# A change to a kernel

A Trainium2 kernel in raw Bass. Each change is traced through the code before it is run; then its result is given, and at the end why.

## The inputs

The reference program's inputs, by name, type and shape:

~~~text
L0_attn_z: float32 [4, 1024, 256]
L0_attn_ln_scale: float32 [256]
L0_attn_ln_bias: float32 [256]
L0_attn_w_qkv: float32 [256, 768]
L0_attn_w_proj: float32 [256, 256]
L0_attn_b_proj: float32 [256]
L0_ffn_index_b: int32 [512]
L0_ffn_index_t: int32 [512]
L0_ffn_sw1: float32 [128, 256]
L0_ffn_sb1: float32 [128]
L0_ffn_sw2: float32 [128, 256]
L0_ffn_sb2: float32 [128]
L0_ffn_sw3: float32 [256, 128]
L0_ffn_sb3: float32 [256]
L0_ffn_s_ln_g: float32 [128]
L0_ffn_s_ln_b: float32 [128]
L0_ffn_sg_w: float32 [1, 256]
L0_ffn_sg_b: float32 [1]
L0_ffn_eg_w: float32 [8, 256]
L0_ffn_eg_b: float32 [8]
L0_ffn_exp_bias: float32 [8]
L0_ffn_ew1: float32 [8, 128, 256]
L0_ffn_eb1: float32 [8, 128]
L0_ffn_ew2: float32 [8, 128, 256]
L0_ffn_eb2: float32 [8, 128]
L0_ffn_ew3: float32 [8, 256, 128]
L0_ffn_eb3: float32 [8, 256]
L0_ffn_sel_ln_g: float32 [128]
L0_ffn_sel_ln_b: float32 [128]
~~~

## The kernel

This version passes the check below. Parts that the changes do not touch are left out, as marked.

~~~python
import struct
from contextlib import ExitStack
import concourse.bass as bass
from concourse import mybir
P = 128
B, N, D = 4, 1024, 256
H, HD = 16, 16
E, F = 8, 128
M = 512
NT = N // P
KD = D // P
EPS = 1e-5
GH = 4
G = H // GH
HALF = 512
NH = N // HALF
HU = G * NH
QT = HALF // P
KR = 3 * HD
KM = KR + 2
VS = HD + 1
VW = 32
MT = M // P
PRODUCTS = [(0, 0), (1, 0), (0, 1), (2, 0), (1, 1), (0, 2)]
STACK = [(par, r // 3 * 4, 64 * par + r % 3 * HD, k, q) for r, (k, q) in enumerate(PRODUCTS) for par in range(2)]
ONES = struct.unpack("<f", struct.pack("<HH", 0x3F80, 0x3F80))[0]
SL = HU * NT
NS = B * SL
LEAD = 12
SLOTS = NS + LEAD + 3
# ... lines 31 to 45 left out
D_AT = (43, 51, 14, 19)
ROWS = 16 * (1 + GH)
def ring_order():
# ... lines 49 to 51 left out
        w, tau = divmod(t, SL)
# ... lines 53 to 68 left out
    last = B - 1
# ... lines 70 to 76 left out
RING = [item for t in range(-1, SLOTS + 1) for item in RING_AT[t]]
R_INDEX = {item: i for i, item in enumerate(RING)}
# ... lines 79 to 81 left out
    return key[0] in BY_ACT or key[0] in ADDED and key[1] < B - 1
# ... lines 83 to 97 left out
def build(nc, x, ln_params, w_q, w_k, w_v, w_proj, b_proj, index_b, index_t, sw12, sb12, sw3, sb3,
# ... lines 99 to 107 left out
    with ExitStack() as ctx:
        def sb(name, shape, dt=f32):
            return ctx.enter_context(nc.sbuf_tensor(name, shape, dt))
        def sem(name):
            return ctx.enter_context(nc.semaphore(name))
        x_sb = sb("x_sb", [P, NT, D])
        zn = sb("zn", [P, NT, D])
        zT = sb("zT", [P, KD, N])
        yT = sb("yT", [P, KD, N])
        x1 = sb("x1", [P, NT, D])
        hid = sb("hid", [P, NT, D])
        yA = sb("yA", [P, KD, N])
        sums = sb("sums", [P, NH, HALF])
        total = sb("total", [P, NH, GH * HALF // P])
        over = sb("over", [P, NH, GH * HALF // P])
        act = sb("act", [P, NT, F])
        qkf = sb("qkf", [P, N])
        resid = sb("resid", [P, N])
        parts = sb("parts", [P, 2, 3, N], bf16)
        qp = sb("qp", [P, NH, H, HALF], bf16)
        kp = sb("kp", [P, H, N], bf16)
        vaug = sb("vaug", [P, 2, NT, VS * H + VW - VS + 1])
        prob = sb("prob", [P, 2, GH, HALF])
        oT = sb("oT", [P, 2, HALF])
        wq = sb("wq", [P, KD, D])
        wk = sb("wk", [P, KD, D])
        wv = sb("wv", [P, KD, D])
        wp = sb("wp", [P, KD, D])
        w12 = sb("w12", [P, KD, 2 * F])
        w3 = sb("w3", [P, 1, D])
        wg = sb("wg", [P, KD, 1 + E])
# ... lines 139 to 145 left out
        lnp = sb("lnp", [P, 2, KD])
        hln = sb("hln", [P, 4])
        mhalf = sb("mhalf", [P, NT])
        ident = sb("ident", [P, P])
        iota = sb("iota", [P, E])
        iotai = sb("iotai", [P, E], i32)
        mx = sb("mx", [P, 2, GH * QT * 2])
        nm = sb("nm", [P, 2, GH * QT])
        mp = sb("mp", [GH * QT, 2, 2, P], bf16)
# ... lines 155 to 178 left out
        ohT = qkf[0:E, 0:M]
        ohTb = qkf[:, M:M + M // 2].bitcast(bf16)
        pickb = resid[:, HALF:N].bitcast(bf16).rearrange("p (e n) -> p e n", e=E)
        xg, xgn = (yA[:, i, :].rearrange("p (t d) -> p t d", d=D) for i in range(2))
        pick = qkf[0:E, :].rearrange("p (e n) -> p e n", e=E)
# ... lines 184 to 189 stand in the diff
        kflat = kp[:, :, :].rearrange("p h n -> p (h n)").bitcast(f32)
        we12 = kflat[:, 0:KD * E * 2 * F].rearrange("p (k e f) -> p k e f", k=KD, e=E)
        we3 = kflat[:, KD * E * 2 * F:KD * E * 2 * F + E * D].rearrange("p (e d) -> p e d", e=E)
        mout = resid[:, 0:D]
        fixed = resid[0:2, 0:HALF].bitcast(bf16)
# ... lines 195 to 200 stand in the diff
        s_fixed = sem("fixed_rows_filled")
        s_scale0 = sem("first_scale")
        s_zhalf = sem("first_half_normalized")
        s_k0 = sem("first_keys_stacked")
        s_q0 = sem("first_queries_stacked")
# ... lines 206 to 215 left out
        r_full = sem("ring_filled")
# ... lines 217 to 234 left out
        s_mrow = [sem("maxima_rows_even"), sem("maxima_rows_odd")]
        s_av = sem("value_product_step")
        s_oT = sem("output_evacuated")
        s_total = [sem("sums_spread_first_half"), sem("sums_spread_second_half")]
        s_over = [sem("reciprocals_stored_first_half"), sem("reciprocals_stored_second_half")]
# ... lines 240 to 245 stand in the diff
        s_hc = sem("hidden_chain")
        s_res = sem("result_ready")
        s_x1st = sem("x1_stored")
        s_out = sem("out_stored")
        s_idx = sem("index_steps")
# ... lines 251 to 270 left out
        def expert_bank(i):
            return sbuf2[1][:, i * HALF:(i + 1) * HALF].rearrange("p (t d) -> p t d", t=2)
        def routing(e):
            return sbuf2[0][:, e % 2 * HALF:(e % 2 + 1) * HALF]
# ... lines 275 to 280 left out
        const_loads = [
            (bproj[:, :], b_proj.partition_broadcast(P)),
            (wp[:, :, :], w_proj.rearrange("(k p) n -> p k n", p=P)),
# ... lines 284 to 296 left out
        PACK = [16 * len(STACK), 16 * len(STACK) * NH]
# ... lines 298 to 305 left out
        def _(sp):
            def load_x(b):
                sp.dma_start(x_sb[:, :, :], x_tiles[b, :, :, :]).then_inc(s_xin, 16)
            def pack_step(b, c, i):
                for n in range(3 * i, 3 * i + 3):
                    if n in (0, len(STACK)):
                        sp.wait_ge(s_third, 2 * KD * b + c + (n > 0) + 1)
                        if b > 0:
                            sp.wait_ge(s_av, SL * (b - 1) + (SL // 2 if c < 2 else SL))
                    par, plane, row, k, q = STACK[n if n < len(STACK) else (n - len(STACK)) // NH]
                    rows, h0, src = slice(row, row + HD), c // 2 * 8 + plane, slice(par * 64, par * 64 + 64)
                    if n < len(STACK):
                        sp.dma_start(kp[rows, h0:h0 + 4, :], parts[src, 0, k, :]).then_inc(s_pack[0], 16)
                    else:
                        qh = n % NH
                        sp.dma_start(qp[rows, qh, h0:h0 + 4, :],
                                     parts[src, 1, q, qh * HALF:(qh + 1) * HALF]).then_inc(s_pack[1], 16)
            def result_rows(u):
# ... lines 324 to 339 stand in the diff
                sp.wait_ge(s_recip, u + 1)
                sp.dma_start(over_dram[u, :].rearrange("(p n) -> p n", p=P), over[:, u % NH, :]).then_inc(s_over[u % NH], 16)
            def reciprocals_in(u):
                b, g, qh = u // HU, u % HU // NH, u % NH
                n = 4 * b + 2 * (g // 2) + qh
                row = GH * HD * (g % 2)
                sp.wait_ge(s_over[qh], 16 * (u // NH + 1))
                if g % 2 == 0 and n >= 2:
                    sp.wait_ge(s_div, n - 1)
                sp.dma_start(sums[row:row + GH * HD, qh, :],
                             over_dram[u, :].rearrange("(i o n) -> i o n", i=GH, o=1).to_broadcast([GH, HD, HALF]))\
                  .then_inc(s_rows[qh], 16)
            sp.dma_start(x_sb[:, 0:4, :], x_tiles[0, :, 0:4, :]).then_inc(s_xhalf, 16)
            sp.dma_start(x_sb[:, 4:8, :], x_tiles[0, :, 4:8, :]).then_inc(s_xin, 16)
            for dst, src in first_loads:
                sp.dma_start(dst, src).then_inc(s_first, 16)
            sp.wait_ge(s_src, 1)
            for par in range(2):
                for h in (0, 8):
                    first = plane_of(h, 1)
                    sp.dma_start(kp[64 * par + KR:64 * par + KM, first:first + 4, :],
                                 fixed[:, :].rearrange("p (o n) -> p o n", o=1).to_broadcast([2, 4, N]))                      .then_inc(s_fixed, 16)
            sp.dma_start(idx_in[:, 0, :], index_b.rearrange("(p c) -> p c", p=P)).then_inc(s_idxin, 16)
            sp.dma_start(idx_in[:, 1, :], index_t.rearrange("(p c) -> p c", p=P)).then_inc(s_idxin, 16)
            for dst, src in const_loads:
                sp.dma_start(dst, src).then_inc(s_const, 16)
            sp.wait_ge(s_part, 2)
            for part in range(2):
                if part == 1:
                    sp.wait_ge(s_second, 1)
                for par, plane, row, k, q in LARGEST:
                    if k == part:
                        sp.dma_start(kp[row:row + HD, plane:plane + 4, :], parts[par * 64:par * 64 + 64, 0, k, :])\
                          .then_inc(s_k0, 16)
            sp.wait_ge(s_part, 4)
            for part in range(2):
                if part == 1:
                    sp.wait_ge(s_second, 2)
                for par, plane, row, k, q in LARGEST:
                    if par == 1 and q == part:
                        sp.dma_start(qp[row:row + HD, 0, plane:plane + 4, :],
                                     parts[par * 64:par * 64 + 64, 1, q, 0:HALF]).then_inc(s_q0, 16)
            sp.wait_ge(s_third, 1)
            for par, plane, row, k, q in REST:
                sp.dma_start(kp[row:row + HD, plane:plane + 4, :], parts[par * 64:par * 64 + 64, 0, k, :])\
                  .then_inc(s_pack[0], 16)
            sp.wait_ge(s_third, 2)
            for par, plane, row, k, q in REST:
                sp.dma_start(qp[row:row + HD, 0, plane:plane + 4, :], parts[par * 64:par * 64 + 64, 1, q, 0:HALF])\
                  .then_inc(s_pack[1], 16)
            for par, plane, row, k, q in STACK:
                sp.dma_start(qp[row:row + HD, 1, plane:plane + 4, :], parts[par * 64:par * 64 + 64, 1, q, HALF:N])\
# ... lines 392 to 395 left out
            for t in range(SLOTS):
                w, tau = divmod(t, SL)
                if tau in MT_AT and 0 <= t // 8 - 1 < B * HU:
                    u = t // 8 - 1
                    g, qh = u % HU // NH, u % NH
                    sp.wait_ge(rv_free, TAKEN["mt", u][1] + 1)
                    first = plane_of(g * GH, 1)
                    for par in range(2):
                        for j in range(2):
                            row = 64 * par + KR + j
                            sp.dma_start(qp[row:row + 1, qh, first:first + 2, :],
                                         mp[GH // 2 * QT * par:GH // 2 * QT * (par + 1), u % 2, j, :])\
# ... lines 408 to 414 stand in the diff
                    if t == first + 4 and u < B * HU - 1:
                        reciprocals_in(u)
                if w < B and 12 <= tau < 24:
                    pack_step(w, 2, tau - 12)
                if w + 1 < B and 46 <= tau < 58:
# ... lines 420 to 426 left out
                if 1 <= w < B and tau == 32:
                    sp.wait_ge(s_x1, w)
                    sp.dma_start(x1_tiles[w - 1, :, :, :], x1[:, :, :]).then_inc(s_x1st, 16)
                if tau == 33 and w + 2 < B:
                    if w == 0:
                        sp.wait_ge(s_norm["z"], 2)
                    load_x(w + 2)
# ... lines 434 to 439 stand in the diff
                if w == B and tau == 11:
                    sp.wait_ge(s_res, B - 1)
                    sp.dma_start(out_tiles[B - 2, :, :, :], hid[:, :, :]).then_inc(s_out, 16)
            last = B - 1
            sp.wait_ge(s_av, NS)
            sp.dma_start(we12, ew12.rearrange("(k p) e f -> p k e f", p=P)).then_inc(s_we, 16)
            sp.dma_start(we3, ew3).then_inc(s_we, 16)
            for i in range(2):
                sp.wait_ge(s_x1, B + i)
                sp.dma_start(x1_tiles[last, :, 4 * i:4 * i + 4, :], x1[:, 4 * i:4 * i + 4, :]).then_inc(s_x1st, 16)
            sp.wait_ge(s_res, B)
            sp.dma_start(out_tiles[last, :, :, :], hid[:, :, :]).then_inc(s_out, 16)
# ... lines 452 to 455 left out
        def _(pool):
            nc.gpsimd.memset(mhalf[:, :], -0.5).then_inc(s_half, 1)
            nc.gpsimd.memset(ident[:, :], 0.0)
            nc.gpsimd.iota(iotai[:, :], pattern=[[1, E]], base=0, channel_multiplier=0).then_inc(s_iota, 1)
            pool.wait_ge(s_iota, 1)
            nc.gpsimd.affine_select(out=ident[:, :], in_=ident[:, :], compare_op=ALU.not_equal, fill=1.0,
# ... lines 462 to 465 left out
            nc.gpsimd.memset(vaug[:, :, :, 0:VS * H].rearrange("p a t (h c) -> p (a t) h c", c=VS)[:, :, :, HD:VS],
# ... lines 467 to 474 left out
            def rstd_of(k, n, t0, T, a):
                pool.wait_ge(s_mean[k], n + 1)
                step(nc.gpsimd.tensor_scalar(lv[k][:, t0:t0 + T], mv[k][:, t0:t0 + T, 1], 1.0, EPS, ALU.mult, ALU.add))
                nc.gpsimd.tensor_tensor(rstd[k][:, a, t0:t0 + T], lv[k][:, t0:t0 + T], mhalf[:, 0:T], ALU.pow)\
                    .then_inc(s_rstd[k], 1)
            def mean_of(k, n, a, width):
                half = st6[k == "z"]
                mean0, sq0, mean1, sq1 = half[:, :, 1], half[:, :, 2], half[:, :, 4], half[:, :, 5]
# ... lines 483 to 486 left out
                nc.gpsimd.tensor_scalar(neg[k][:, a, :], sum_m[:, :], -0.5, 0.0, ALU.mult, ALU.add)
                nc.gpsimd.tensor_scalar(sum_q[:, :], sum_q[:, :], 1.0 / width, 0.0, ALU.mult, ALU.add)
                step(nc.gpsimd.tensor_tensor(dif_q[:, :], dif_m[:, :], dif_m[:, :], ALU.mult))
                step(nc.gpsimd.tensor_scalar(dif_q[:, :], dif_q[:, :], 0.25, 0.0, ALU.mult, ALU.add))
                nc.gpsimd.tensor_tensor(mv[k][:, :, 1], sum_q[:, :], dif_q[:, :], ALU.add).then_inc(s_mean[k], 1)
            def neg_of(k, a):
                step(nc.gpsimd.tensor_scalar(neg[k][:, a, :], mv[k][:, :, 0], -1.0, 0.0, ALU.mult, ALU.add))
            def scaled(dst, src, k, a, scale, width):
                for t in range(NT):
                    ins = nc.gpsimd.tensor_scalar(dst[:, t, 0:width], src[:, t, 0:width], neg[k][:, a, t:t + 1],
                                                  scale[:, t:t + 1], ALU.add, ALU.mult)
                return ins
            def z_chain(b):
# ... lines 500 to 509 left out
                if b >= 3:
                    pool.wait_ge(r_full, R_INDEX["x", b - 3, 3] + 1)
                scaled(zn, x_sb, "z", a, r12, D).then_inc(s_norm["z"], 1)
            def z_with_bias(b):
# ... lines 514 to 518 left out
                scaled(x1, x_sb, "z", a, rstd["z"][:, a, :], D).then_inc(s_zs, 1)
                pool.wait_ge(s_zs, b + 1)
                nc.gpsimd.tensor_tensor(x1[:, :, :], x1[:, :, :],
                                        bproj[:, :].rearrange("p (o d) -> p o d", o=1).to_broadcast([P, NT, D]),
                                        ALU.add).then_inc(s_zb, 1)
            def add(kind, b, i):
# ... lines 525 to 527 left out
                t = slice(2 * i, 2 * i + 2)
                if kind == "p":
                    nc.gpsimd.tensor_tensor(x1[:, t, :], x1[:, t, :], zn[:, t, :], ALU.add).then_inc(s_added[kind], 1)
                else:
                    nc.gpsimd.tensor_tensor(hid[:, t, :], hid[:, t, :], {"h": b12, "w": b3}[kind][:, :]
                                            .rearrange("p (o d) -> p o d", o=1).to_broadcast([P, 2, D]),
                                            ALU.add).then_inc(s_added[kind], 1)
            def over_sums(b, kk, qh):
                u = HU * b + (2 * kk + 1) * NH + qh
                cols = slice(qh * HALF, (qh + 1) * HALF)
                pool.wait_ge(s_rows[qh], ROWS * (u // NH + 1))
                nc.gpsimd.tensor_tensor(yA[:, kk, cols], yA[:, kk, cols], sums[:, qh, :], ALU.mult).then_inc(s_div, 1)
            def residual(b, c):
                n = 2 * KD * b + c
# ... lines 542 to 545 left out
            def split(b, c):
                n = 2 * KD * b + c
                pool.wait_ge(s_resid, n + 1)
                nc.gpsimd.tensor_scalar(parts[:, c % 2, 1, :], resid[:, :], 1.0, 0.0, ALU.mult, ALU.add)\
# ... lines 550 to 559 left out
            step(nc.gpsimd.tensor_scalar(lv2[:, :], mv["z"][:, :, 1], 1.0 + EPS, EPS * EPS, ALU.mult, ALU.add))
# ... lines 561 to 566 left out
            for t in range(SLOTS):
                w, tau = divmod(t, SL)
                if tau == (4 if w == 0 else 3) and w < B:
                    residual(w, 2)
                    split(w, 2)
                if tau == (11 if w == 0 else 4) and w + 1 < B:
                    z_chain(w + 1)
# ... lines 574 to 579 stand in the diff
                    pool.wait_ge(s_rstd["f"], w - 1)
                    scaled(hid, hid, "f", 0, rstd["f"][:, 0, :], D).then_inc(s_norm["f"], 1)
                    pool.wait_ge(s_norm["f"], w - 1)
                    nc.gpsimd.tensor_tensor(hid[:, :, :], hid[:, :, :], x1[:, :, :], ALU.add).then_inc(s_res, 1)
                if 1 <= w <= B and tau == (15 if w < B else 2):
                    z_with_bias(w - 1)
                if tau in D_AT:
                    kk, qh = divmod(D_AT.index(tau), NH)
                    if 0 <= w - kk and w - kk < B and (w, qh) != (B, 1):
                        over_sums(w - kk, kk, qh)
# ... lines 590 to 592 left out
                if 1 <= w < B and tau == 25:
# ... lines 594 to 596 left out
                    scaled(x1, x1, "y", 0, rstd["y"][:, 0, :], D).then_inc(s_norm["y"], 1)
                    pool.wait_ge(s_norm["y"], w)
                    nc.gpsimd.tensor_tensor(x1[:, :, :], x1[:, :, :], x_sb[:, :, :], ALU.add).then_inc(s_x1, 1)
                if w + 1 < B and tau == 35:
                    split(w + 1, 0)
                if 1 <= w < B and tau == 36:
# ... lines 603 to 605 left out
                    if w + 1 < B:
                        pool.wait_ge(r_full, R_INDEX["z", w + 1, 3] + 1)
                    scaled(zn, x1, "x", 0, rstd["x"][:, 0, :], D).then_inc(s_norm["x"], 1)
# ... lines 609 to 621 left out
            pool.wait_ge(s_third, 2 * KD * B)
            nc.gpsimd.memset(resid[:, HALF:N], 0.0)
# ... lines 624 to 632 left out
            pool.wait_ge(r_full, R_INDEX["p", B - 1, 3] + 1)
# ... lines 634 to 658 left out
        def _(sc):
            def take_r(*key):
                sc.wait_ge(r_full, R_INDEX[key] + 1)
# ... lines 662 to 667 left out
            def ring_item(key):
                kind, b = key[0], key[1]
                if kind == "z":
                    i = key[2]
                    if i == 0 and b == 1:
                        sc.wait_ge(s_lead, 4)
                    elif i == 0 and b > 1:
                        sc.wait_ge(r_full, R_INDEX["qk", b - 1, 3, 1] + 1)
                    evac_T(zT, key, i, lnp[:, 0, i // NH:i // NH + 1], lnp[:, 1, i // NH:i // NH + 1])
                elif kind == "qk":
                    c, h = key[2], key[3]
                    n = 2 * KD * b + c
                    half = slice(h * HALF, (h + 1) * HALF)
                    i = NH * (c - 2) + h
                    if n >= 2 and b == 0:
                        sc.wait_ge(s_lead, i + 1)
# ... lines 684 to 686 left out
                    if h == 0 and n >= 1:
                        sc.wait_ge(s_resid, n)
                    if h == 0 and n >= 2:
                        sc.wait_ge(s_third, n - 1)
                        sc.wait_ge(s_pack[c % 2], packed(c % 2, n // 2))
                        if n == 2:
                            sc.wait_ge(s_k0, K0)
                        if n == 3:
                            sc.wait_ge(s_q0, Q0)
                    nc.scalar.activation(qkf[:, half], src[:, :], ACT.Copy).then_inc(taken, 1)
                    sc.wait_ge(taken, count)
                    nc.scalar.activation(parts[:, c % 2, 0, half], qkf[:, half], ACT.Copy).then_inc(s_part, 1)
                elif kind == "v":
                    i = key[2]
                    src = take_r(*key)
                    if i == 0 and b >= 2:
                        sc.wait_ge(s_av, SL * (b - 1))
                    if i == 0 and b == 0:
                        sc.wait_ge(s_vset, 1)
# ... lines 706 to 710 left out
                elif kind == "u":
                    evac_T(yT, key, key[2], hln[:, 0:1], hln[:, 1:2])
                elif kind in ADDED:
                    src = take_r(*key)
                    if kind == "p" and key[2] == 0:
                        sc.wait_ge(r_full, R_INDEX["z", min(b + 2, B - 1), 3] + 1)
                    elif kind == "h" and key[2] == 0 and b > 0:
                        sc.wait_ge(s_out, 16 * b)
                    elif kind == "w" and key[2] == 0:
                        sc.wait_ge(s_hc, 4 * b + 4)
                    dst = zn if kind == "p" else hid
                    nc.scalar.activation(dst[:, 2 * key[2]:2 * key[2] + 2, :].rearrange("p t d -> p (t d)"), src[:, :],
# ... lines 723 to 726 left out
            sc.wait_ge(s_half, 1)
            nc.scalar.activation(ex2[:, 0, :], mhalf[:, 0:2], ACT.Exp)
            sc.wait_ge(s_first, C_FIRST)
# ... lines 730 to 732 left out
            for part in range(2):
                if part == 0:
                    sc.wait_ge(s_part, 4)
                else:
                    sc.wait_ge(s_second, 2)
                for par, plane, row, k, q in LARGEST:
                    if par == 0 and q == part:
                        nc.scalar.dma_start(qp[row:row + HD, 0, plane:plane + 4, :],
                                            parts[par * 64:par * 64 + 64, 1, q, 0:HALF]).then_inc(s_q0, 16)
                for i in range(2 * part, 2 * part + 2):
                    ring_item(("v", 0, i))
            sc.wait_ge(s_const, C_ALL)
            for t in range(SLOTS):
# ... lines 746 to 750 left out
                if t in QK_LEAD:
                    i = QK_LEAD.index(t)
                    ring_item(("qk", 0, 2 + i // NH, i % NH))
                for a in range(2):
                    if 0 <= e < NS:
                        if e >= 2 and a == 0:
                            sc.wait_ge(s_av, e - 1)
                        sc.wait_ge(s_full, 2 * e + a + 1)
                        nc.scalar.activation(prob[:, e % 2, 2 * a:2 * a + 2, :].rearrange("p g n -> p (g n)"),
                                             sbuf2[a][:, :], ACT.Exp, scale=0.25).then_inc(s_free, 1)
                if e % 8 == 0 and 0 < e <= NS:
                    u = e // 8 - 1
                    sc.wait_ge(s_av, 8 * u + 8)
                    if u >= NH:
                        sc.wait_ge(s_rows[u % NH], ROWS * (u // NH))
                    nc.scalar.activation(oT[:, u % 2, :], obank[:, :], ACT.Copy).then_inc(s_oT, 1)
                if 1 <= w < B and tau in (46, 48):
                    i = int(tau == 48)
# ... lines 769 to 779 stand in the diff
            for kk in range(KD):
                sc.wait_ge(s_tfull, kk + 1)
                nc.scalar.activation(zT[:, kk, 0:M], sbuf2[0][:, kk * M:(kk + 1) * M], ACT.Identity)\
                    .then_inc(s_tfree, 1)
            sc.wait_ge(rv_free, TAKEN["gate",][1] + 1)
            nc.scalar.activation(gexp[:, :, :], gate[:, :, :], ACT.Tanh, scale=0.5).then_inc(s_ge, 1)
            sc.wait_ge(rv_free, TAKEN["oh",][1] + 1)
            nc.scalar.activation(ohT, ohTb[0:E, :], ACT.Copy).then_inc(s_oh, 1)
            sc.wait_ge(rv_free, TAKEN["h", last, 3][1] + 1)
            tanh(2 * last, 0, NT)
            sc.wait_ge(rv_free, TAKEN["mh", 1][1] + 1)
            sc.wait_ge(r_full, R_INDEX["x", last, 3] + 1)
            nc.scalar.activation(mact[:, 0:MT, :], mhid[:, :, 0:F], ACT.Tanh, scale=0.5).then_inc(s_he, 1)
            sc.wait_ge(s_g, 8)
            nc.scalar.activation(ex2[:, :, :], sc2[:, :, :], ACT.Exp).then_inc(s_ge, 1)
            for i in range(2):
                sc.wait_ge(s_mef, i + 1)
                nc.scalar.activation(mact[:, MT + 2 * i:MT + 2 * i + 2, :], expert_bank(i)[:, :, 0:F], ACT.Tanh, scale=0.5)\
                    .then_inc(s_he, 1)
            def evac_hidden(dst, key, width, g):
                src = take_r(*key)
                nc.scalar.activation(dst, src[:, 0:width], ACT.Identity, scale=hln[:, g:g + 1], bias=hln[:, g + 1:g + 2])\
                    .then_inc(ra_free, 1)
            evac_hidden(eT[:, 0:2 * P], ("te", 0), 2 * P, 2)
            evac_hidden(gT, ("tg",), M, 0)
            for i in range(2):
                ring_item(("u", last, i))
            evac_hidden(eT[:, 2 * P:4 * P], ("te", 1), 2 * P, 2)
        @block.tensor
        def _(pe):
            def open_r(*key):
                i = R_INDEX[key]
                if i >= 3:
                    by_act, n = TAKEN[RING[i - 3]]
                    pe.wait_ge(ra_free if by_act else rv_free, n + 1)
                return ring[i % 3]
            def open_s(i):
# ... lines 817 to 820 left out
                return sbuf2[i % 2]
            def transpose_in(key, src, kk, h):
                dst = open_r(*key)
                for t in range(4):
                    ins = nc.tensor.transpose(dst[:, t * P:(t + 1) * P], src[:, 4 * h + t, kk * P:(kk + 1) * P],
                                              ident[:, :])
                ins.then_inc(r_full, 1)
            def project(key, src, i, w, kd):
                dst = open_r(*key)
                for t in range(2 * i, 2 * i + 2):
                    for k in range(kd):
                        ins = nc.tensor.matmul(dst[:, (t - 2 * i) * D:(t - 2 * i + 1) * D], src[:, k, t * P:(t + 1) * P],
                                               w[:, k, :], start=(k == 0), stop=(k == kd - 1))
                ins.then_inc(r_full, 1)
            def keys_or_queries(dst, c, h):
                w, mt = (wk, wq)[c % 2], c // 2
                for k in range(KD):
                    ins = nc.tensor.matmul(dst[:, :], w[:, k, mt * P:(mt + 1) * P], zT[:, k, h * HALF:(h + 1) * HALF],
                                           start=(k == 0), stop=(k == KD - 1))
                return ins
            def ring_item(key):
                kind, b = key[0], key[1]
                if kind == "z":
# ... lines 844 to 847 left out
                    transpose_in(key, zn, key[2] // NH, key[2] % NH)
                elif kind == "qk":
# ... lines 850 to 854 left out
                    keys_or_queries(open_r(*key), c, h).then_inc(r_full, 1)
                elif kind == "v":
                    if key[2] == 0:
                        pe.wait_ge(ra_free, TAKEN["z", b, 3][1] + 1)
                    project(key, zT, key[2], wv, KD)
# ... lines 860 to 867 stand in the diff
                        pe.wait_ge(s_norm["x"], b + 1)
                    if key[2] == 1 and b == B - 1:
                        pe.wait_ge(s_norm["x"], B + 1)
                    transpose_in(key, zn, key[2] // NH, key[2] % NH)
                elif kind == "h":
# ... lines 873 to 876 left out
                    project(key, yT, key[2], w12, KD)
                elif kind == "u":
# ... lines 879 to 881 left out
                elif kind == "w":
# ... lines 883 to 890 left out
            for t in range(SLOTS):
                e = t - LEAD
                def max_products(js):
                    u = t // 8
                    g, qh = u % HU // NH, u % NH
# ... lines 896 to 903 left out
                    if t == SL // HU and js[0] == 0:
                        pe.wait_ge(s_pack[1], packed(1, 1))
                    for j in js:
                        h, qt, kh = max_item(t, j)
                        rows, h = slice(64 * (h % 2), 64 * (h % 2) + KR), plane_of(g * GH + h, 0)
                        dst = open_r("max", t, j)
                        nc.tensor.matmul(dst[:, :], qp[rows, qh, h, qt * P:(qt + 1) * P],
                                         kp[rows, h, kh * HALF:(kh + 1) * HALF],
                                         start=True, stop=True).then_inc(r_full, 1)
                def scores(a):
                    u, kt = e // 8, e % 8
                    g, qh = u % HU // NH, u % NH
                    dst = open_s(2 * e + a)
# ... lines 917 to 921 left out
                    for plane in range(2):
                        h = plane_of(g * GH + 2 * a, plane)
                        for j in range(2):
                            rows = slice(64 * j, 64 * j + (KM if plane else KR))
                            ins = nc.tensor.matmul(dst[:, j * HALF:(j + 1) * HALF], kp[rows, h, kt * P:(kt + 1) * P],
                                                   qp[rows, qh, h, :], start=plane == 0, stop=plane == 1)
                    ins.then_inc(s_full, 1)
                def value_product(v):
                    u, kt = v // 8, v % 8
                    b, g = u // HU, u % HU // NH
                    if kt == 0 and u > 0:
                        pe.wait_ge(s_oT, u)
# ... lines 934 to 936 left out
                    for i in range(GH):
                        c0 = (g * GH + i) * VS
                        ins = nc.tensor.matmul(obank[i * VW:(i + 1) * VW, :], vaug[:, b % 2, kt, c0:c0 + VW],
                                               prob[:, v % 2, i, :], start=(kt == 0), stop=(kt == NT - 1))
                    ins.then_inc(s_av, 1)
                def items():
                    for key in RING_AT[t]:
                        if key[0] == "mt":
                            u = key[1]
                            dst = open_r("mt", u)
                            pe.wait_ge(s_nm, u + 1)
                            nc.tensor.transpose(dst[0:GH * QT, 0:P], nm[:, u % 2, :], ident[:, :]).then_inc(r_full, 1)
                        elif key[0] != "max":
# ... lines 950 to 959 left out
                if t in QK_LEAD:
                    i = QK_LEAD.index(t)
                    keys_or_queries(sbuf2[i // 2][:, i % 2 * HALF:(i % 2 + 1) * HALF], 2 + i // NH, i % NH)\
                        .then_inc(s_lead, 1)
                if t < NS:
                    max_products(range(2, 4))
# ... lines 966 to 973 stand in the diff
            for kk in range(KD):
                for t in range(MT):
                    ins = nc.tensor.transpose(sbuf2[0][:, kk * M + t * P:kk * M + (t + 1) * P],
                                              xgn[:, t, kk * P:(kk + 1) * P], ident[:, :])
                ins.then_inc(s_tfull, 1)
            ring_item(("h", last, 3))
            pe.wait_ge(s_tfree, KD)
            dst = open_r("gate")
            for c in range(MT):
                for k in range(KD):
                    ins = nc.tensor.matmul(dst[:, c * 16:c * 16 + 1 + E], zT[:, k, c * P:(c + 1) * P], wg[:, k, :],
                                           start=(k == 0), stop=(k == KD - 1))
            ins.then_inc(r_full, 1)
            for i in range(MT // 2):
                project(("mh", i), zT, i, w12, KD)
            pe.wait_ge(s_g, 6)
            dst = open_r("oh")
            for c in range(MT):
                ins = nc.tensor.transpose(dst[0:E, c * P:(c + 1) * P], onehot[:, c, :], ident[:, :])
            ins.then_inc(r_full, 1)
# ... lines 994 to 999 left out
            def open_tiles(i, bias):
                for t in range(2):
                    m = slice((2 * i + t) * P, (2 * i + t + 1) * P)
                    nc.tensor.matmul(expert_bank(i)[:, t, :], ohT[:, m], bias[:, :], start=(t == 0), stop=False,
                                     skip_group_check=True)
            def add_tiles(i, lhs, w, stop):
                for t in range(2):
                    m = slice((2 * i + t) * P, (2 * i + t + 1) * P)
# ... lines 1008 to 1010 left out
            broadcast(0, 0, M)
            broadcast(1, 0, M)
            pe.wait_ge(s_oh, 1)
            for i in range(2):
                open_tiles(i, eb12)
                for e in range(E):
                    for k in range(KD):
                        if i == 0:
                            pe.wait_ge(s_xm, KD * e + k + 1)
                        ins = add_tiles(i, xm[:, k, e, :], we12[:, k, e, :], e == E - 1 and k == KD - 1)
                    if i == 0 and e + 2 < E:
                        broadcast(e + 2, 0, M)
                ins.then_inc(s_mef, 1)
            def hidden_T(key, t0, T):
                dst = open_r(*key)
                for t in range(T):
                    ins = nc.tensor.transpose(dst[:, t * P:(t + 1) * P], mact[:, t0 + t, :], ident[:, :])
                ins.then_inc(r_full, 1)
# ... lines 1029 to 1033 left out
            def routed_out(i):
                dst = open_r("mw", i)
# ... lines 1036 to 1038 left out
                ins.then_inc(r_full, 1)
# ... lines 1040 to 1057 left out
            for i in range(2):
                ring_item(("u", last, i))
# ... lines 1060 to 1062 left out
            for i in range(4):
                ring_item(("w", last, i))
# ... lines 1065 to 1067 left out
        def _(ve):
            def take_r(*key):
                ve.wait_ge(r_full, R_INDEX[key] + 1)
                return ring[R_INDEX[key] % 3]
# ... lines 1072 to 1083 left out
            def normalize(k, n, dst, src, t0, T, width):
                ve.wait_ge(s_rstd[k], n + 1)
                for t in range(t0, t0 + T):
                    ins = nc.vector.tensor_scalar(dst[:, t, 0:width], src[:, t, 0:width], mv[k][:, t, 0:1],
                                                  rstd[k][:, 0, t:t + 1], ALU.subtract, ALU.mult)
                ins.then_inc(s_norm[k], 1)
            def add_bias(key, t, dst, bias):
                src = take_r(*key)
                return nc.vector.tensor_tensor(dst[:, t:t + 2, :], src[:, :].rearrange("p (t d) -> p t d", t=2),
                                               bias[:, :].rearrange("p (o d) -> p o d", o=1)
                                               .to_broadcast([P, 2, D]), ALU.add).then_inc(rv_free, 1)
            def add_x1(b, i):
                src = take_r("p", b, i)
                if i == 0:
                    ve.wait_ge(s_zb, b + 1)
                nc.vector.tensor_tensor(x1[:, 2 * i:2 * i + 2, :], src[:, :].rearrange("p (t d) -> p t d", t=2),
                                        x1[:, 2 * i:2 * i + 2, :], ALU.add).then_inc(rv_free, 1)
            def gate_first(n, a, h1):
                ve.wait_ge(s_he, n + 1)
                nc.vector.scalar_tensor_tensor(a, a, 1.0, h1, ALU.add, ALU.mult).then_inc(s_hc, 1)
            def gate_second(n, a, h2):
                ve.wait_ge(s_hc, 2 * n + 1)
                nc.vector.scalar_tensor_tensor(a, a, 0.5, h2, ALU.mult, ALU.mult).then_inc(s_hc, 1)
# ... lines 1107 to 1110 left out
            def gated(n, t0, T):
                gate_product(n, act[:, t0:t0 + T, :], hid[:, t0:t0 + T, 0:F], hid[:, t0:t0 + T, F:2 * F])
            def reciprocals(u):
                qh = u % NH
                ve.wait_ge(s_total[qh], 16 * (u // NH + 1))
# ... lines 1116 to 1130 stand in the diff
                if n >= 1:
                    ve.wait_ge(s_third, n)
                nc.vector.tensor_tensor(resid[:, :], qkf[:, :], parts[:, c % 2, 0, :], ALU.subtract)\
                    .then_inc(s_resid, 1)
            def ring_item(key):
# ... lines 1136 to 1145 left out
                elif kind == "mt":
                    u = key[1]
                    src = take_r(*key)
                    nc.vector.tensor_copy(mp[:, u % 2, 0, :], src[0:GH * QT, 0:P]).then_inc(s_m1, 1)
                    ve.wait_ge(s_m1, u + 1)
                    nc.vector.tensor_tensor(mp[:, u % 2, 1, :], src[0:GH * QT, 0:P], mp[:, u % 2, 0, :],
# ... lines 1152 to 1165 left out
            for t in range(NT):
                ins = nc.vector.tensor_scalar(zn[:, t, :], x_sb[:, t, :], mv["z"][:, t, 0:1], r12[:, t:t + 1],
                                              ALU.subtract, ALU.mult)
# ... lines 1169 to 1174 left out
            nc.vector.tensor_scalar(idxn[:, 0, :], idxf[:, 0, :], 0.0, float(B), ALU.is_lt, ALU.mult)
            nc.vector.tensor_scalar(idxn[:, 1, :], idxf[:, 1, :], 0.0, float(N), ALU.is_lt, ALU.mult)\
# ... lines 1177 to 1180 left out
            nc.vector.tensor_scalar(idxn[:, 0, :], idxf[:, 0, :], float(N), None, ALU.mult).then_inc(s_idx, 1)
# ... lines 1182 to 1196 left out
            for t in range(SLOTS):
# ... lines 1198 to 1218 left out
                if 1 <= w < B:
                    for i in slots_of(tau, Y_STATS):
# ... lines 1221 to 1223 left out
                        ins = stats_of("y", x1, 2 * i, 2, D)
                        if i == 3:
                            ins.then_inc(s_stats["y"], 1)
                    for i in slots_of(tau, X_STATS):
                        ve.wait_ge(s_x1, w)
                        ins = stats_of("x", x1, 4 * i, 4, D)
                        if i == 1:
                            ins.then_inc(s_stats["x"], 1)
# ... lines 1232 to 1237 stand in the diff
                    n = int(tau == 49)
                    gate_first(2 * (w - 1) + n, act[:, 4 * n:4 * n + 4, :], hid[:, 4 * n:4 * n + 4, 0:F])
                    gate_second(2 * (w - 1) + n, act[:, 4 * n:4 * n + 4, :], hid[:, 4 * n:4 * n + 4, F:2 * F])
                if 1 <= w < B and tau == 49:
                    ve.wait_ge(s_mean["x"], w)
                    for i in range(2):
                        ve.wait_ge(s_hc, 4 * (w - 1) + 2 * i + 2)
                        ins = stats_of("u", act, 4 * i, 4, F)
                    ins.then_inc(s_stats["u"], 1)
                for key in RING_AT[t]:
                    if key[0] == "max" and (e >= 0 or key[2] >= 2):
                        ring_item(key)
# ... lines 1250 to 1263 stand in the diff
                    ins.then_inc(s_stats["y"], 1)
# ... lines 1265 to 1272 stand in the diff
                ve.wait_ge(s_x1, B + h)
                stats("x", x1, last + h, 4 * h, 4, D)
            for h in range(2):
                normalize("x", last + h, zn, x1, 4 * h, 4, D)
            ve.wait_ge(s_out, 16 * last)
            for i in range(2):
                add_bias(("h", last, i), 2 * i, hid, b12)
# ... lines 1280 to 1284 left out
            normalize("m", 0, xgn, xg, 0, MT, D)
            for i in range(2, 4):
                add_bias(("h", last, i), 2 * i, hid, b12)
            src = take_r("gate")
            nc.vector.tensor_tensor(gate[:, :, :], src[:, 0:16 * MT].rearrange("p (c n) -> p c n", n=16)[:, :, 0:1 + E],
                                    bgate[:, :].rearrange("p (o n) -> p o n", o=1).to_broadcast([P, MT, 1 + E]),
                                    ALU.add).then_inc(rv_free, 1)
            ve.wait_ge(s_ge, 1)
            nc.vector.tensor_scalar(gate[:, :, :], gexp[:, :, :], 0.5, 0.5, ALU.mult, ALU.add).then_inc(s_g, 2)
            ve.wait_ge(s_g, 2)
            nc.vector.tensor_tensor(gsel[:, :, :], gate[:, :, 1:1 + E],
                                    bexp[:, :].rearrange("p (o n) -> p o n", o=1).to_broadcast([P, MT, E]),
# ... lines 1297 to 1315 left out
            nc.vector.tensor_copy(ohTb[0:E, :], src[0:E, 0:M]).then_inc(rv_free, 1)
            for e in range(E):
                ve.wait_ge(s_bc, e + 1)
                for k in range(KD):
                    nc.vector.tensor_tensor(xm[:, k, e, :], zT[:, k, 0:M], routing(e), ALU.mult).then_inc(s_xm, 1)
            ve.wait_ge(s_g, 6)
            nc.vector.tensor_tensor(ohs[:, :, :], onehot[:, :, :], gate[:, :, 1:1 + E], ALU.mult).then_inc(s_g, 1)
# ... lines 1323 to 1325 left out
            gated(2 * last, 0, NT)
            stats("u", act, last, 0, NT, F)
            gate_product(2 * B - 1, mact[:, 0:MT, :], mhid[:, :, 0:F], mhid[:, :, F:2 * F])
            stats("g", mact, 0, 0, MT, F)
            normalize("u", last, act, act, 0, NT, F)
# ... lines 1331 to 1334 left out
            nc.vector.reciprocal(sum2[:, :], sum2[:, :]).then_inc(s_mix, 1)
            ve.wait_ge(s_mix, 3)
            nc.vector.tensor_tensor(wt2[:, :, :], ex2[:, :, :],
                                    sum2[:, :].rearrange("p (c o) -> p c o", o=1).to_broadcast([P, MT, 2]),
                                    ALU.mult).then_inc(s_mix, 1)
# ... lines 1340 to 1345 left out
            def masked_hidden(i, e):
# ... lines 1347 to 1350 left out
                nc.vector.tensor_tensor(zm[:, e, m], eT[:, m], routing(e)[:, 0:2 * P], ALU.mult).then_inc(s_zm, 1)
# ... lines 1352 to 1358 left out
            def routed_result(i):
                half = slice(2 * i, 2 * i + 2)
                normalize("o", i, mhid, mhid, 2 * i, 2, D)
                ve.wait_ge(s_norm["o"], i + 1)
                nc.vector.tensor_tensor(mhid[:, half, :], mhid[:, half, :], xg[:, half, :], ALU.add).then_inc(s_mres, 1)
# ... lines 1364 to 1371 left out
            for i in range(4):
                add_bias(("w", last, i), 2 * i, hid, b3)
                ve.wait_ge(rv_free, TAKEN["w", last, i][1] + 1)
# ... lines 1375 to 1389 left out
            nc.vector.tensor_tensor(hid[:, :, :], hid[:, :, :], x1[:, :, :], ALU.add).then_inc(s_res, 1)
# ... lines 1391 to 1433 left out
~~~

## The check

Each version is built for the chip and then run in the instruction-level simulator with its race detector on. The run must end, and the outputs must be finite and agree with the reference within bounds. A version can fail by a data race, a semaphore race, a deadlock, NaN or inf, wrong values, a read of memory that it has not written, or a refusal by the build. The simulator fills memory that was never written with NaN and refuses most reads of bytes that still belong to an earlier tile.

## Change 1, to the kernel above

~~~diff
--- before.py
+++ after.py
@@ -184,6 +184,7 @@
         mhid = x_sb[:, 0:MT, :]
         mact = zn[:, :, 0:F]
         gT, eT = zT[:, 0, M:2 * M], zT[:, 1, M:2 * M]
+        wx = zT[:, 0, M:M + D]
         xm = qp[:, :, :, :].rearrange("p a h n -> p (a h n)").bitcast(f32)\
             .rearrange("p (k e m) -> p k e m", k=KD, e=E)
         zm = vaug[:, :, :, :].rearrange("p a t c -> p (a t c)")[:, 0:E * M].rearrange("p (e m) -> p e m", e=E)
@@ -195,6 +196,8 @@
         sbuf2 = [ctx.enter_context(nc.psum_tensor(f"sc{i}", [P, 2 * HALF], f32)) for i in range(2)]
         ring = [ctx.enter_context(nc.psum_tensor(f"ring{i}", [P, HALF], f32)) for i in range(3)]
         obank = ctx.enter_context(nc.psum_tensor("obank", [P, HALF], f32))
+        by_token = sbuf2[0][:, 0:GH * GH]
+        by_row = [sbuf2[1][:, h * HALF:h * HALF + HALF // 2] for h in range(NH)]
         s_xhalf = sem("first_half_of_x_loaded")
         s_half = sem("exponents_made")
         s_src = sem("fixed_rows_source_made")
@@ -240,6 +243,13 @@
         s_rows = [sem("result_rows_first_half"), sem("result_rows_second_half")]
         s_recip = sem("reciprocal_sums")
         s_div = sem("results_divided")
+        s_div64 = sem("last_half_group_divided")
+        s_wxz = sem("last_weights_cleared")
+        s_wx = sem("last_weights_loaded")
+        s_sum4 = sem("last_sums_by_token")
+        s_over4 = sem("last_reciprocals_by_token")
+        s_spread = sem("last_reciprocals_by_row")
+        s_odiv = sem("last_results_divided")
         s_clear = sem("weight_rows_cleared")
         s_x1 = sem("x1_ready")
         s_he = sem("hidden_tanh")
@@ -324,16 +334,12 @@
                 b, g, qh = u // HU, u % HU // NH, u % NH
                 row, cols = GH * HD * (g % 2), slice(qh * HALF, (qh + 1) * HALF)
                 sp.wait_ge(s_oT, u + 1)
-                if u < B * HU - 1:
-                    if u >= NH:
-                        sp.wait_ge(s_recip, u - 1)
-                    sp.dma_start(total[:, qh, :], oT[HD:P:VW, qh, :]).then_inc(s_total[qh], 16)
-                else:
-                    sp.dma_start(sums[row:row + GH * HD, qh, :], oT[HD:P:VW, qh, :].rearrange("p (o n) -> p o n", o=1)
-                                 .to_broadcast([GH, HD, HALF])).then_inc(s_rows[qh], 16)
+                if u >= NH:
+                    sp.wait_ge(s_recip, u - 1)
+                sp.dma_start(total[:, qh, :], oT[HD:P:VW, qh, :]).then_inc(s_total[qh], 16)
                 if u % HU == 0 and b > 0:
                     sp.wait_ge(r_full, R_INDEX["p", b - 1, 3] + 1)
-                for i in range(GH if u < B * HU - 1 else GH // 2):
+                for i in range(GH):
                     sp.dma_start(yA[row + i * HD:row + (i + 1) * HD, g // 2, cols],
                                  oT[i * VW:i * VW + HD, qh, :]).then_inc(s_rows[qh], 16)
             def reciprocals_out(u):
@@ -408,7 +414,7 @@
                               .then_inc(s_mrow[u % 2], 16)
                 for u in range(B * HU):
                     first = 8 * u + 8 + LEAD + (4 if u % HU == 0 else 1)
-                    if t == first:
+                    if t == first and u < B * HU - 1:
                         result_rows(u)
                     if t == first + 3 and u < B * HU - 1:
                         reciprocals_out(u)
@@ -434,6 +440,11 @@
                 if 2 <= w < B and tau == 24:
                     sp.wait_ge(s_res, w - 1)
                     sp.dma_start(out_tiles[w - 2, :, :, :], hid[:, :, :]).then_inc(s_out, 16)
+                if w == B - 1 and tau == 9:
+                    sp.wait_ge(s_wxz, 1)
+                    for i in range(GH):
+                        sp.dma_start(wx[i * VW:i * VW + HD, :], w_proj[D - GH * HD + i * HD:D - GH * HD + (i + 1) * HD, :])\
+                          .then_inc(s_wx, 16)
                 if w == B and tau == 0:
                     sp.wait_ge(s_x1, B - 1)
                     load_x(B - 1)
@@ -574,6 +585,9 @@
                 if tau == (6 if w == 0 else 5) and w < B:
                     residual(w, 3)
                     split(w, 3)
+                if w == B - 1 and tau == 5:
+                    pool.wait_ge(r_full, R_INDEX["qk", B - 1, 3, 1] + 1)
+                    nc.gpsimd.memset(wx, 0.0).then_inc(s_wxz, 1)
                 if 2 <= w <= B and tau == (6 if w < B else F_AT[1][1]):
                     mean_of("f", w - 2, 0, D)
                     rstd_of("f", w - 2, 0, NT, 0)
@@ -769,11 +783,6 @@
                     sc.wait_ge(s_added["h"], 4 * (w - 1) + 2 * i + 2)
                     tanh(2 * (w - 1) + i, 4 * i, 4)
             last = B - 1
-            u = B * HU - 1
-            sc.wait_ge(s_oT, u + 1)
-            for i in range(GH // 2, GH):
-                nc.scalar.dma_start(yA[GH * HD + i * HD:GH * HD + (i + 1) * HD, KD - 1, HALF:N],
-                                    oT[i * VW:i * VW + HD, u % 2, :]).then_inc(s_rows[1], 16)
             for key in RING_AT[SLOTS]:
                 if key[0] == "x":
                     ring_item(key)
@@ -860,8 +869,6 @@
                 elif kind == "p":
                     if key[2] % 2 == 0:
                         pe.wait_ge(s_div, 4 * b + 3 + key[2] // 2)
-                    elif key[2] == 3 and b == B - 1:
-                        pe.wait_ge(s_div, 4 * b + 5)
                     project(key, yA, key[2], wp, KD)
                 elif kind == "x":
                     if key[2] == 0:
@@ -966,8 +973,43 @@
                 if 0 <= e - 1 < NS:
                     value_product(e - 1)
             last = B - 1
+            row = GH * HD
+            def last_p(i, ts):
+                dst = open_r("p", last, i) if ts[0] == 0 else ring[R_INDEX["p", last, i] % 3]
+                for t in ts:
+                    out_t, m = dst[:, t * D:(t + 1) * D], slice((2 * i + t) * P, (2 * i + t + 1) * P)
+                    nc.tensor.matmul(out_t, yA[:, 0, m], wp[:, 0, :], start=True, stop=False)
+                    if i < 2:
+                        ins = nc.tensor.matmul(out_t, yA[:, 1, m], wp[:, 1, :], start=False, stop=True)
+                    else:
+                        m4 = slice((2 * i + t) * P - HALF, (2 * i + t + 1) * P - HALF)
+                        nc.tensor.matmul(out_t, yA[0:row, 1, m], wp[0:row, 1, :], start=False, stop=False)
+                        ins = nc.tensor.matmul(out_t, oT[:, 1, m4], wx, start=False, stop=True)
+                if ts[-1] == 1:
+                    ins.then_inc(r_full, 1)
+            pe.wait_ge(s_div, 4 * last + 3)
+            last_p(0, (0,))
+            pe.wait_ge(s_oT, B * HU)
+            for c in range(GH):
+                ins = nc.tensor.matmul(by_token[:, c * GH:(c + 1) * GH], oT[:, 1, c * P:(c + 1) * P], ident[:, HD:P:VW],
+                                       start=True, stop=True)
+            ins.then_inc(s_sum4, 1)
+            last_p(0, (1,))
+            for c in range(GH):
+                if c % 2 == 0:
+                    pe.wait_ge(s_over4, 2 + c // 2)
+                ins = nc.tensor.matmul(by_row[c // 2][:, c % 2 * P:(c % 2 + 1) * P], sums[:, 1, c * P:(c + 1) * P], ident[:, :],
+                                       start=True, stop=True)
+                if c % 2 == 1:
+                    ins.then_inc(s_spread, 1)
+            last_p(1, (0, 1))
+            pe.wait_ge(s_div64, 1)
+            pe.wait_ge(s_wx, 16 * GH)
+            for i in range(2):
+                pe.wait_ge(s_odiv, i + 1)
+                last_p(2 + i, (0, 1))
             for key in RING_AT[SLOTS]:
-                if key[0] in ("p", "x") or key[0] == "h" and key[2] < 3:
+                if key[0] == "x" or key[0] == "h" and key[2] < 3:
                     ring_item(key)
             pe.wait_ge(s_norm["m"], 1)
             pe.wait_ge(s_free, 2 * NS)
@@ -1116,15 +1158,6 @@
                 if u >= NH:
                     ve.wait_ge(s_over[qh], 16 * (u // NH))
                 nc.vector.reciprocal(over[:, qh, :], total[:, qh, :]).then_inc(s_recip, 1)
-            def last_results(i):
-                n = HALF // 2
-                rows, cols = slice(P // 2, P), slice(i * n, (i + 1) * n)
-                if i == 0:
-                    ve.wait_ge(s_rows[1], ROWS * HU // NH * B)
-                nc.vector.reciprocal(sums[rows, 1, cols], sums[rows, 1, cols]).then_inc(s_recip, 1)
-                ve.wait_ge(s_recip, B * HU + i)
-                y = yA[:, KD - 1, HALF + i * n:HALF + (i + 1) * n]
-                nc.vector.tensor_tensor(y, y, sums[:, 1, cols], ALU.mult).then_inc(s_div, 1)
             def residual(b, c):
                 n = 2 * KD * b + c
                 ve.wait_ge(s_part, 2 * n + 2)
@@ -1232,6 +1265,10 @@
                 for u in range(B * HU - 1):
                     if t == 8 * u + 8 + LEAD + (6 if u % HU == 0 else 3):
                         reciprocals(u)
+                if t == SLOTS - 5:
+                    ve.wait_ge(s_rows[1], ROWS * (B * HU // NH - 1))
+                    half = yA[0:GH * HD, KD - 1, HALF:N]
+                    nc.vector.tensor_tensor(half, half, sums[0:GH * HD, 1, :], ALU.mult).then_inc(s_div64, 1)
                 if w + 1 < B and tau == 35:
                     residual(w + 1, 0)
                 if 1 <= w < B and tau in (47, 49):
@@ -1250,14 +1287,23 @@
             last = B - 1
             ve.wait_ge(s_wide, 1)
             nc.vector.tensor_copy(pickb[0:E, :, :], pick).then_inc(s_pickb, 1)
+            ve.wait_ge(s_sum4, 1)
+            ve.wait_ge(s_over[1], 16 * (B * HU // NH - 1))
+            nc.vector.reciprocal(over[:, 1, :], by_token).then_inc(s_over4, 1)
+            ve.wait_ge(s_over4, 1)
+            for h in range(2):
+                nc.vector.tensor_copy(sums[:, 1, h * HALF // 2:(h + 1) * HALF // 2].rearrange("p (n r) -> p n r", r=VW),
+                                      over[:, 1, 2 * h * GH:2 * (h + 1) * GH].rearrange("p (n o) -> p n o", o=1)
+                                      .to_broadcast([P, 2 * GH, VW])).then_inc(s_over4, 1)
+            add_x1(last, 0)
+            for h in range(2):
+                ve.wait_ge(s_spread, h + 1)
+                cols = slice(h * HALF // 2, (h + 1) * HALF // 2)
+                nc.vector.tensor_tensor(oT[:, 1, cols], oT[:, 1, cols], by_row[h], ALU.mult).then_inc(s_odiv, 1)
             for i in range(4):
                 h = i // 2
-                if i == 1:
-                    last_results(0)
-                    last_results(1)
-                if i == 3:
-                    normalize("y", last, x1, x1, 0, 4, D)
-                add_x1(last, i)
+                if i > 0:
+                    add_x1(last, i)
                 ve.wait_ge(rv_free, TAKEN["p", last, i][1] + 1)
                 ins = stats_of("y", x1, 2 * i, 2, D)
                 if i % 2 == 1:
@@ -1265,8 +1311,7 @@
                     mean_of("y", last + h, 4 * h, 4)
             for h in range(2):
                 half = slice(4 * h, 4 * h + 4)
-                if h == 1:
-                    normalize("y", B, x1, x1, 4, 4, D)
+                normalize("y", last + h, x1, x1, 4 * h, 4, D)
                 ve.wait_ge(s_norm["y"], B + h)
                 nc.vector.tensor_tensor(x1[:, half, :], x1[:, half, :], x_sb[:, half, :], ALU.add).then_inc(s_x1, 1)
             for h in range(2):
~~~

### Trace

1. The hunks in order.
- `wx = zT[:, 0, M:M + D]`: columns 512 to 767 of `zT[:, 0]`, overlapping `gT`.
- PSUM views: `by_token` is `sbuf2[0][:, 0:16]`; `by_row[h]` is `sbuf2[1][:, 512h:512h+256]`.
- Seven new semaphores.
- `result_rows` loses its last-unit branch and is no longer called for u = 31.
- SP loads four 16-row blocks of `w_proj` into `wx` (`s_wx`); Pool clears `wx` first (`s_wxz`).
- ACT loses its two `yA` DMAs; PE loses the wait `s_div >= 4b+5`.
- PE tail: `last_p`, matmuls into `by_token` and `by_row`; "p" keys leave the `RING_AT[SLOTS]` loop.
- DVE: `last_results` removed; a multiply at `t == SLOTS - 5` (`s_div64`); the tail writes `over[:, 1]`, `sums[:, 1]`, `oT[:, 1]`; `normalize("y")` moves.

2. Numbers. G = 4, NH = 2, HU = 8, SL = 64, NS = 256, SLOTS = 271, ROWS = 80. Unit 31 has b = 3, g = 3, qh = 1. Unit 29 has g = 2, qh = 1, row 0, kk = 1. `s_rows[1]` gets 80 per odd unit: 64 from `result_rows`, 16 from `reciprocals_in`. With unit 31 dropped the final value is 15 × 80 = 1200, and the new wait `ROWS * (B * HU // NH - 1)` is 1200. That is the full count and is reached.

3. `wx` against the readers of `zT`. The memset waits for `r_full` past ("qk", 3, 3, 1), the last key/query matmul on `zT`. The "v" projections of batch 3 also read `zT[:, k, t*P:(t+1)*P]`, tiles 4 and 5 being columns 512 to 767. Their place in `RING` is set in lines 49 to 76, left out. The printed wait before ACT overwrites `zT` for the next batch is `R_INDEX["qk", b - 1, 3, 1] + 1`, the same item, which makes it the kernel's marker for the last reader; no "z" item follows batch 3. SP waits `s_wxz` and posts 64; PE waits `s_wx >= 64`, the full count. The later write of `gT` follows `take_r("tg")`, an `r_full` increment on a PE instruction after `last_p(3)`. No conflict shows in the printed lines.

4. Is the PSUM of `by_token` and `by_row` free? Shapes: `oT[:, 1, cP:(c+1)P]` as lhsT, `ident[:, 16:128:32]` as rhs with 4 columns, output [128, 4]. ACT's last read of `sbuf2` before the `by_token` and `by_row` matmuls is the Exp of e = 255. PE waits `s_oT >= 32`, incremented by ACT's copy for u = 31, which waits `s_av >= 256`; that last value product consumes the last `prob`. Both score buffers are therefore drained. Each group has `start=True, stop=True`, so cleared bits harm nothing. `by_row[0]` and `by_row[1]` start 2 KiB apart, in different banks, so DVE reading one after `s_spread >= 1` meets no PE write in its bank. The later transposes into `sbuf2[0]` come after `last_p(2)`, which waits `s_odiv`, incremented after DVE's read of `by_token`.

5. Values. `by_token[p, 4c+i]` is the sum of head i for token 128c+p. The copy writes `sums[p, 1, 128c + 32i + r] = over[p, 4c+i]`; for h = 1, columns 256 to 511 take `over` 8 to 15. The matmul with `ident` transposes it: `by_row[32i+r, p]` is the reciprocal for head i. `oT[:, 1]` times that gives divided rows. `wx` rows 32i to 32i+15 hold `w_proj` rows 192+16i onward, heads 12 to 15, and the other rows are zero. The junk rows of `oT` come from `vaug` columns that the passing value product already read. The arithmetic agrees with the old path.

6. `s_over4`: reciprocal 1, copies 2 and 3; PE waits 2 for c = 0 and 3 for c = 2. All increments come from DVE. The reciprocal overwrites `over[:, 1]` after `s_over[1] >= 240`, all 15 stores. The read of `over` by the copy is behind `ve.wait_ge(s_over4, 1)`.

7. Who read `sums[:, 1]` before the tail copies overwrite it? Pool first. `D_AT = (43, 51, 14, 19)`: `over_sums(3, 0, 1)` runs at w = 3, tau 51 and reads `sums[:, 1]`; `over_sums(3, 1, 0)` at w = 4, tau 14 (t = 270); (4, 1) is skipped. `s_div` runs 13, 14, 15 for batch 3, and PE waits 4·3+3 = 15 before `last_p(0, (0,))`. `s_sum4` follows, so Pool's read is ordered before the copies. `reciprocals_in(29)` has n = 15 and waits `s_div >= 14`; its write is inside the 1200 that DVE waited for at t = 266.

8. The DVE reader. The multiply at t = 266 reads `sums[0:64, 1, :]` and increments `s_div64`. Only PE waits on `s_div64`, and it does so after `s_sum4` and after the `by_row` matmuls. DVE never waits on it. The copies that overwrite `sums[:, 1]` are on the same engine, later in order. Does another wait order them? `s_sum4` depends on `s_oT >= 32`, `s_div >= 15` and `open_r("p", 3, 0)`. That last call waits `rv_free` or `ra_free` for the ring item three places back. With max items ended at t = 255 and the item's identity in left-out lines, it is not shown that this is a DVE instruction after t = 266. However, `ve.wait_ge(s_over4, 1)` waits for completion of the reciprocal, a DVE instruction issued after the multiply. The Trainium skill, "PSUM — Partial Sum Buffer", states that the VectorE queue is strict FIFO. The Trainium skill, "VectorE: DVE Perf Modes", warns about read-after-write between consecutive operations and says a semaphore or an intervening operation removes it; here the case is write-after-read with an intervening instruction and a completed semaphore wait. It is closed by `ve.wait_ge(s_over4, 1)`.

9. `oT[:, 1]` overwritten in place by DVE. Earlier readers: PE's `by_token` matmuls, done before `s_sum4`; unit 29's DMAs, covered by ACT's wait `s_rows[1] >= 80 × 15` before the copy for u = 31. That wait needs `reciprocals_in(29)`, issued at t = 8·29+8+12+1+4 = 257, after `reciprocals(29)` at DVE t = 255; none of these depends on the copy for u = 31. `last_p(2)` reads m4 columns 0 to 255 after `s_odiv >= 1`, `last_p(3)` columns 256 to 511 after 2. `yA[0:64, 1, 512:]` is read after `s_div64`. `yA[:, 0, 512:]` is covered by `s_div >= 15`.

10. Cycles. PE: `last_p(0,(1,))` increments `r_full`, then waits `s_over4`, which needs only `s_sum4`. DVE: `add_x1(last, 0)` takes p0, then waits `s_spread`, which PE posts without ring waits. `last_p(3)` opens with `rv_free` of p0, posted already. In `last_p(0)` the `by_token` groups between t = 0 and t = 1 use another bank than the ring. `normalize("y", 3)` now follows all four `add_x1`, waiting `s_rstd["y"] >= 4` with unchanged counts. The removed `s_recip` increments 32, 33 and `s_div` 16, 17 have no printed waiter left; `"p"` waits for b = 3 are gone with the keys. Lines 452 to 455 and 1391 to 1433 are left out.

11. Operands. The DVE multiply on `oT` has one PSUM input; the reciprocal reads PSUM and writes SBUF; both inputs of the t = 266 multiply start at partition 0. The 64-row matmul joins full-row matmuls in one group on one bank; the row-tile warning concerns different row tiles of one tiling mode, and this one starts at row 0, like its neighbours, so it shares their rows.

12. Weighing. No certain fault follows from the printed lines. The riskiest new accesses are the overwrite of `sums[:, 1]` after the t = 266 read, closed by `ve.wait_ge(s_over4, 1)`, and the memset of `wx`, closed by the wait on ("qk", 3, 3, 1) subject to the unseen ring order. A data race is the most plausible failure; the forecast is a pass.

Verdict before the run: it passes the check (chance of passing: 66 in 100).

### Result

The version passed the check. It also gave the right result on a Trainium2 chip.

## Why change 1 passed

A near version failed with a data race:

~~~text
PsumBankConflict: PSUM bank conflict (core 0): DVE READ(sc1) and the earlier PE WRITE(sc1) both use PSUM bank 2, partitions 0-31, and nothing orders them: the earlier instruction is PE instruction #4524 and engine DVE is only synchronized with PE instructions through #4522.
Prior Instruction I-10153 :  PE Matmult out=[dt.float32@sc1_set+384:[[1024, 128], [1, 128]]] in=[dt.float32@ident_set:[[128, 128], [1, 128]], dt.float32@sums_set+896:[[1024, 128], [1, 128]]] start_tensor_calc=True stop_tensor_calc=True tile_size=(128, 128) tile_position=(0, 0)  update:S[last_reciprocals_by_row]++1
[cut]
~~~

From that version to this one:

~~~diff
--- before.py
+++ after.py
@@ -197,5 +197,6 @@
         ring = [ctx.enter_context(nc.psum_tensor(f"ring{i}", [P, HALF], f32)) for i in range(3)]
         obank = ctx.enter_context(nc.psum_tensor("obank", [P, HALF], f32))
-        by_token, by_row = sbuf2[0][:, 0:GH * GH], sbuf2[1][:, 0:HALF]
+        by_token = sbuf2[0][:, 0:GH * GH]
+        by_row = [sbuf2[1][:, h * HALF:h * HALF + HALF // 2] for h in range(NH)]
         s_xhalf = sem("first_half_of_x_loaded")
         s_half = sem("exponents_made")
@@ -998,5 +999,5 @@
                 if c % 2 == 0:
                     pe.wait_ge(s_over4, 2 + c // 2)
-                ins = nc.tensor.matmul(by_row[:, c * P:(c + 1) * P], sums[:, 1, c * P:(c + 1) * P], ident[:, :],
+                ins = nc.tensor.matmul(by_row[c // 2][:, c % 2 * P:(c % 2 + 1) * P], sums[:, 1, c * P:(c + 1) * P], ident[:, :],
                                        start=True, stop=True)
                 if c % 2 == 1:
@@ -1299,5 +1300,5 @@
                 ve.wait_ge(s_spread, h + 1)
                 cols = slice(h * HALF // 2, (h + 1) * HALF // 2)
-                nc.vector.tensor_tensor(oT[:, 1, cols], oT[:, 1, cols], by_row[:, cols], ALU.mult).then_inc(s_odiv, 1)
+                nc.vector.tensor_tensor(oT[:, 1, cols], oT[:, 1, cols], by_row[h], ALU.mult).then_inc(s_odiv, 1)
             for i in range(4):
                 h = i // 2
~~~

The most fragile place is `by_row`. PE writes it in four matmuls and posts `s_spread` after c = 1 and c = 3. DVE reads the first half after `s_spread >= 1`, while PE may still be running c = 2 and c = 3. The rule comes from the Trainium skill, "PSUM — Partial Sum Buffer": two engines on one bank and quadrant collide even on disjoint columns, so PSUM is guarded by bank, not by address. The message agrees.

The line `sbuf2[1][:, h * HALF:h * HALF + HALF // 2]` keeps it right. The halves are columns 0 to 255 and 512 to 767, starting 512 fp32 apart, one 2 KiB bank. The first read shares no bank with the open writes.

The near version had `sbuf2[1][:, 0:HALF]`, all four blocks in one bank. Its message shows the write `sc1_set+384`, column 3 × 128, so c = 3, fed by `sums_set+896` (512 + 384) and posting `last_reciprocals_by_row`. DVE was synchronized through #4522, two instructions before #4524, which fits c = 1. The DVE read is not printed; it is likely the h = 0 multiply into `oT`. The near version on a chip: not run.

The trace in hindsight. The forecast was right. Step 4 decided it: the halves of `by_row` lie in different banks. One clause of step 10 is false: `s_over4` does not need only `s_sum4`, because DVE's reciprocal also stands behind `ve.wait_ge(s_over[1], 16 * (B * HU // NH - 1))` and `ve.wait_ge(s_wide, 1)`. The printed lines show no cycle through the first, and what posts `s_wide` is left out. The counts 1200, 240, t = 257, 255, 266, 270 and `s_div` 15 recount correctly. Step 3 rested on the left-out ring order of the "v" items, step 8 set an unseen ring item aside and rested on `ve.wait_ge(s_over4, 1)`, step 10 rested on left-out waiters and on the left-out ring order of the "p" items, and step 11 on an inference about the 64-row matmul. The pass settles these for the simulator; the chip run gave the right result. Step 12 ranked `sums[:, 1]` and `wx` as riskiest and omitted `by_row`, the place where the near version failed.

To carry over. When a change lets VectorE read part of a PSUM result while TensorE still writes the rest, compute the 2 KiB bank and quadrant of the part read and of every write not yet covered by the wait. Disjoint columns within one bank do not separate them.
